# A change to a kernel

A Trainium2 kernel in raw Bass. Each change is traced through the code before it is run; then its result is given, and at the end why.

## The inputs

From the reference program:

~~~python
kernel_name = 'mk_audio_tower_d1_tok_audfeat512_r4_58e2a1'
~~~

The reference program's inputs, by name, type and shape:

~~~text
x: float32 [64, 750, 2]
L0_tok_W: float32 [256, 128]
L0_tok_b: float32 [128]
L0_tok_gamma: float32 [128]
L0_tok_beta: float32 [128]
L0_attn_W_dq: float32 [128, 64]
L0_attn_W_uq: float32 [64, 128]
L0_attn_W_qr: float32 [64, 16]
L0_attn_W_dkv: float32 [128, 85]
L0_attn_W_ukv: float32 [85, 256]
L0_attn_W_kr: float32 [128, 16]
L0_attn_W_o: float32 [128, 128]
L0_attn_q_ln_g: float32 [64]
L0_attn_q_ln_b: float32 [64]
L0_attn_kv_ln_g: float32 [85]
L0_attn_kv_ln_b: float32 [85]
L0_ffn_Wuz: float32 [256, 128]
L0_ffn_buz: float32 [256]
L0_ffn_Wwz: float32 [256, 256]
L0_ffn_bwz: float32 [256]
L0_ffn_Wur: float32 [256, 128]
L0_ffn_bur: float32 [256]
L0_ffn_Wwr: float32 [256, 256]
L0_ffn_bwr: float32 [256]
L0_ffn_Wu: float32 [256, 128]
L0_ffn_bu: float32 [256]
L0_ffn_Ww: float32 [256, 256]
L0_ffn_bw: float32 [256]
L0_ffn_Wo: float32 [128, 256]
L0_ffn_bo: float32 [128]
~~~

## The kernel

This version passes the check below. Parts that the changes do not touch are left out, as marked.

~~~python
from contextlib import ExitStack
import numpy as np
import concourse.bass as bass
from concourse import mybir
F32 = mybir.dt.float32
BF16 = mybir.dt.bfloat16
ALU = mybir.AluOpType
ACT = mybir.ActivationFunctionType
AX_X = mybir.AxisListType.X
B = 64
T = 10
NT = T // 2
D = 128
HEADS, DH, R = 8, 16, 2
HD = DH + R
QR = HEADS * R
DQ, DKV = D // 2, 2 * D // 3
H = 256
KC = H // 128
# ... lines 20 to 23 left out
LAT = 2 * DKV + QR
KVR = DKV + QR
TOKW = 0
# ... lines 27 to 38 stand in the diff
ROWS_KV = 112
WX = 0
WH = WX + 3 * H
WO = WH + 3 * KC * H
PACK_G = WO + KC * D
RG, ZG, CG = range(3)
GROUPS = [[0], [1, 2], [3, 4]]
XF = 2 * len(GROUPS[0]) + 1
KEYS = [[(0, 2)], [(0, 4)], [(0, 3), (3, 6)], [(0, 4), (4, 8)], [(0, 3), (3, 6), (6, 10)]]
# ... lines 48 to 54 stand in the diff
    ("xg_turn", 1), ("r_x", 1), ("c_x", 1), ("r", 2, 0), ("r", 2, 1), ("z_x", 1), ("z", 2), ("c", 2, 0), ("c", 2, 1),
    ("proj", 2), ("h1_turn", 2), ("lat", 2), ("c_turn", 2), ("k", 2), ("q", 2), ("v", 2), ("r", 3, 0), ("r", 3, 1),
# ... lines 57 to 61 left out
    ("c", 7, 1), ("mix", 4), ("h2", 4), ("xg_turn", 4), ("out", 2), ("r_x", 4),
    ("c_x", 4), ("r", 8, 0), ("r", 8, 1), ("z_x", 4), ("z", 8), ("c", 8, 0), ("c", 8, 1), ("out", 3), ("out", 4, 0),
# ... lines 64 to 70 stand in the diff
    ("h1T", 2), ("ckvT", 2), ("cqT", 2), ("k", 2), ("v", 2), ("exp", 2), ("tr", 3, 0), ("tr", 3, 1), ("tz", 3),
    ("tc", 3, 0), ("tc", 3, 1), ("onT", 2), ("xg", 2), ("h2h", 2), ("xgT", 2), ("ot", 0), ("tr", 4, 0), ("tr", 4, 1),
# ... lines 73 to 75 left out
    ("tc", 7, 1), ("exp", 4), ("onT", 4), ("xg", 4), ("h2h", 4), ("xgT", 4), ("ot", 2), ("tr", 8, 0), ("tr", 8, 1),
    ("tz", 8), ("tc", 8, 0), ("tc", 8, 1), ("ot", 3), ("ot", 4, 0), ("tr", 9, 0), ("tr", 9, 1), ("tz", 9),
# ... lines 78 to 90 stand in the diff
    ("reduce", 3, 0), ("prod", 3, 1), ("reduce", 3, 1), ("softmax", 3), ("rh", 5, 0), ("rh", 5, 1), ("keep", 5),
    ("move", 5, 0), ("hs", 5, 0), ("move", 5, 1), ("hs", 5, 1), ("pn", 3), ("stats_gru", 3), ("o", 1), ("rh", 6, 0),
# ... lines 93 to 95 left out
    ("stats_gru", 4), ("o", 2), ("rh", 8, 0), ("rh", 8, 1), ("keep", 8), ("move", 8, 0), ("hs", 8, 0), ("move", 8, 1),
    ("hs", 8, 1), ("o", 3), ("o", 4, 0), ("rh", 9, 0), ("rh", 9, 1), ("keep", 9), ("move", 9, 0), ("hs", 9, 0),
# ... lines 98 to 111 stand in the diff
        def bank(name):
            return ctx.enter_context(nc.psum_tensor(name, [128, 512], F32))
        def sem(name):
            return ctx.enter_context(nc.semaphore(name))
# ... lines 116 to 155 stand in the diff
        prod = sb("prod", [128, NT, T, HEADS, HD])
        sc = sb("sc", [128, NT, T, HEADS])
# ... lines 158 to 168 left out
        xgT = sb("xgT", [128, NT, D])
        stats = sb("stats", [128, NT, 5, 6])
# ... lines 171 to 177 stand in the diff
        move = sb("move", [128, KC, B])
        ot = sb("ot", [128, NT, D])
        o = sb("o", [128, NT, D])
        turn_ps = bank("turn_ps")
        mm_ps = bank("mm_ps")
        y_ps = bank("y_ps")
        r_ps = [bank(f"r{m}_ps") for m in range(KC)]
        z_ps = bank("z_ps")
        c_ps = [bank(f"c{m}_ps") for m in range(KC)]
        s_x_first = sem("s_x_first")
        s_x = sem("s_x")
        s_w_tok = sem("s_w_tok")
        s_wa = sem("s_wa")
# ... lines 191 to 197 stand in the diff
        s_zeros = sem("s_zeros")
        s_warm = sem("s_warm")
        s_ident = sem("s_ident")
        s_centre = sem("s_centre")
# ... lines 202 to 230 stand in the diff
        s_lat = sem("s_lat")
        s_cn = sem("s_cn")
        s_cT_ps = sem("s_cT_ps")
        s_cqT = sem("s_cqT")
# ... lines 235 to 264 left out
        s_tz = sem("s_tz")
        s_tc = sems("s_tc")
# ... lines 267 to 271 left out
        s_ot = sem("s_ot")
        s_o = sem("s_o")
        s_stored = sem("s_stored")
        block = ctx.enter_context(nc.Block())
# ... lines 276 to 286 stand in the diff
            return z_ps[:, m * 2 * B + (t % 2) * B:m * 2 * B + (t % 2 + 1) * B]
        def z_both(t):
            return z_ps[:, 0:4 * B].rearrange("p (m e b) -> p m e b", m=KC, e=2)[:, :, t % 2, :]
# ... lines 290 to 292 left out
        def span(g):
            return GROUPS[g][0], GROUPS[g][-1] + 1
# ... lines 295 to 303 left out
        def _(sp):
            sp.dma_start(x_sb[:, 0:XF * D], x[:, 0:XF * D]).then_inc(s_x_first, 16)
# ... lines 306 to 311 stand in the diff
                    sp.wait_ge(s_o, j + 1 if j < NT - 1 else j + 1 + par)
                    sp.dma_start(out[:, 2 * j + par, :], o[par * B:(par + 1) * B, j, :]).then_inc(s_stored, 16)
            sp.wait_ge(s_stored, 16 * T)
        @block.gpsimd
        def _(pool):
# ... lines 317 to 335 stand in the diff
                    pool.wait_ge(s_mv_tok, b)
                    nc.gpsimd.tensor_scalar(ve[:, a:b, 3], mv[:, a:b, 3, 1], 1.0, EPS_TOK, ALU.mult, ALU.add) \
                        .then_inc(s_ve_tok, 1)
# ... lines 339 to 356 stand in the diff
                    pool.wait_ge(s_eps_h, j + 1)
                    pool.wait_ge(s_mv_lat, 2 * b)
# ... lines 359 to 385 stand in the diff
                    pool.wait_ge(s_pn, j + 1)
                    weights = pn[:, j, lo:hi, :].rearrange("p s h -> p (s h)").unsqueeze(2) \
                        .broadcast_to([128, (hi - lo) * HEADS, DH])
                    nc.gpsimd.tensor_tensor(prod_v[:, j, lo:hi, :, :].rearrange("p s h d -> p (s h) d"),
                                            v[:, lo:hi, :].rearrange("p s (h d) -> p (s h) d", h=HEADS), weights,
                                            ALU.mult).then_inc(s_prod_v, 1)
# ... lines 392 to 398 left out
                if stage == "rstd_gru":
                    pool.wait_ge(s_mv_gru, j + 1)
                    nc.gpsimd.tensor_scalar(ve[:, j, 4:5], mv[:, j, 4, 1:2], 1.0, EPS, ALU.mult, ALU.add) \
                        .then_inc(s_ve_gru, 1)
                    pool.wait_ge(s_ve_gru, j + 1)
                    nc.gpsimd.tensor_tensor(rstd[:, j, 4:5], ve[:, j, 4:5], minus_half[:, 0:1], ALU.pow) \
                        .then_inc(s_rstd_gru, 1)
        @block.scalar
        def _(act):
# ... lines 408 to 417 stand in the diff
                    if j == 0:
                        nc.scalar.copy(xT[:, 0:XF * B], turn_ps[:, 0:XF * B]).then_inc(s_xT, 1)
                    else:
                        nc.scalar.copy(xT[:, XF * B:], c_ps[1][:, 0:(T + 1 - XF) * B]).then_inc(s_xT, 1)
# ... lines 422 to 426 left out
                if stage == "cqT":
# ... lines 428 to 436 stand in the diff
                    act.wait_ge(s_cT_ps, j + 1)
                    act.wait_ge(s_wkv, 16)
                    keys = turn_ps[0:KVR, n * D:2 * n * D].rearrange("p (t b) -> p t b", t=2 * n)
                    nc.scalar.activation(ckvT[:, 2 * a:2 * b, :, :],
                                         keys.unsqueeze(2).broadcast_to([KVR, 2 * n, 2, B]), ACT.Identity,
                                         bias=w_kv[0:KVR, GKV + 1:GKV + 2], scale=w_kv[0:KVR, GKV:GKV + 1]).then_inc(s_ckvT, 1)
                if stage == "prep_q":
                    a, b = TOKENS[j]
# ... lines 445 to 452 stand in the diff
                    act.wait_ge(s_wkv, 16)
                    nc.scalar.copy(dst[:, :, :, 0:DH],
                                   w_kv[0:KVR, 0:D].rearrange("p (h d) -> p h d", h=HEADS).unsqueeze(1)
                                   .broadcast_to([KVR, b - a, HEADS, DH])).then_inc(s_wkt, 1)
# ... lines 457 to 459 left out
                if stage == "k":
                    act.wait_ge(s_k_ps, j + 1)
                    nc.scalar.copy(k[:, 2 * j:2 * j + 2, :].rearrange("p s c -> p (s c)"),
                                   y_ps[:, 0:2 * HEADS * HD]).then_inc(s_k, 1)
                if stage == "v":
                    act.wait_ge(s_v_ps, j + 1)
                    nc.scalar.copy(v[:, 2 * j:2 * j + 2, :].rearrange("p s c -> p (s c)"),
                                   (y_ps if j else c_ps[0])[:, 0:2 * D]).then_inc(s_v, 1)
# ... lines 468 to 474 stand in the diff
                    nc.scalar.activation(p[:, j, 0:S, :], scm[:, j, 0:S, :], ACT.Exp, scale=SCALE).then_inc(s_p, 1)
                if stage == "onT":
                    act.wait_ge(s_onT_ps, j + 1)
                    nc.scalar.copy(onT[:, j, :], turn_ps[:, 0:D]).then_inc(s_onT, 1)
                if stage == "xg":
                    act.wait_ge(s_rstd_gru, j + 1)
# ... lines 481 to 487 left out
                if stage == "xgT":
                    act.wait_ge(s_xgT_ps, j + 1)
                    nc.scalar.activation(xgT[:, j, :], turn_ps[:, 0:D], ACT.Copy, bias=1.0).then_inc(s_xgT, 1)
# ... lines 491 to 507 stand in the diff
                        rows_ = slice(0, 2 * B)
# ... lines 509 to 515 stand in the diff
            def moments(s_stats, s_mv, rows_, done):
                for j, at, src in rows_:
                    nc.vector.bn_stats(stats[:, j, at, :], src).then_inc(s_stats, 1)
                for i, (j, at, src) in enumerate(rows_):
                    dve.wait_ge(s_stats, done + i + 1)
                    nc.vector.bn_aggr(mv[:, j, at, :], stats[:, j, at, :]).then_inc(s_mv, 1)
            def centred(dst, src, total, width):
                return nc.vector.scalar_tensor_tensor(out=dst, in0=total, scalar=-1.0 / width, in1=src, op0=ALU.mult,
                                                      op1=ALU.add)
            for stage, j, *part in DVE_ORDER:
                S = 2 * j + 2
                if stage == "prep_tok":
                    dve.wait_ge(s_w_tok, 16)
                    source = w_a[:, TOKW:TOKW + 2 * D].rearrange("p (e d) -> p e d", e=2)
                    nc.vector.tensor_reduce(tok_sum[:, :], source, AX_X, ALU.add).then_inc(s_prep_sum, 1)
# ... lines 531 to 540 stand in the diff
                        nc.vector.tensor_reduce(lat_sum[:, i:i + 1], c_ps[0][:, lo:lo + width], AX_X, ALU.add) \
                            .then_inc(s_lat_sum, 1)
                    nc.vector.tensor_copy(w_d[:, LKR:LAT], c_ps[0][:, LKR:LAT]).then_inc(s_lat_w, 1)
                    nc.vector.tensor_copy(w_d[:, LQ + DQ:LKV], c_ps[0][:, LQ + DQ:LKV]).then_inc(s_lat_w, 1)
# ... lines 545 to 548 left out
                if stage == "prep_out":
                    source = w_a[:, WOUT:WOUT + D]
                    dve.wait_ge(s_wa, 16)
                    nc.vector.tensor_reduce(out_sum[:, :], source, AX_X, ALU.add).then_inc(s_out_sum, 1)
                    dve.wait_ge(s_out_sum, 1)
                    nc.vector.tensor_scalar(w_o2[:, D:D + 1], out_sum[:, :], 1.0 / D, None, ALU.mult) \
                        .then_inc(s_out_w, 1)
# ... lines 556 to 581 stand in the diff
                    dve.wait_ge(s_lat, j + 1)
                    moments(s_stats_lat, s_mv_lat,
                            [(i, s, y_ps[:, (i - a) * LAT + lo:(i - a) * LAT + lo + width])
                             for i in range(a, b) for s, lo, width in ((0, LQ, DQ), (1, LKV, DKV))], 2 * a)
                if stage == "cn":
                    a, b = span(j)
                    n = b - a
                    dve.wait_ge(s_rstd_lat, j + 1)
                    lat = y_ps[:, 0:n * LAT].rearrange("p (j c) -> p j c", j=n)
                    nc.vector.tensor_tensor(cn[:, a:b, 0:2 * DKV].rearrange("p j (s c) -> p j s c", s=2),
# ... lines 592 to 597 stand in the diff
                if stage == "prod":
                    lo, hi = KEYS[j][part[0]]
# ... lines 600 to 604 left out
                if stage == "reduce":
                    lo, hi = KEYS[j][part[0]]
# ... lines 607 to 680 left out
        def _(pe):
            turn_free, mm_free, y_free = [], [], []
# ... lines 683 to 688 left out
            def halves(dst, weights, moving, start, stop):
                for c in range(2):
                    mm = nc.tensor.matmul(dst[c * 64:(c + 1) * 64, :], weights[:, c * 64:(c + 1) * 64], moving,
# ... lines 692 to 698 left out
            for stage, j, *part in PE_ORDER:
                if stage == "fill":
                    warm_up(j)
                if stage == "x_turn":
                    pe.wait_ge(*((s_x_first, 16) if j == 0 else (s_x, 16)))
                    lo, hi, dst = (0, XF, turn_ps) if j == 0 else (XF, T + 1, c_ps[1])
                    for c in range(lo, hi):
                        mm = nc.tensor.transpose(dst[:, (c - lo) * B:(c - lo + 1) * B], x_sb[:, c * D:(c + 1) * D],
                                                 ident[0:B, 0:B])
# ... lines 708 to 729 stand in the diff
                    nc.tensor.matmul(c_ps[0][:, 0:LAT], centre[:, 0:D], w_a[:, WD:WD + LAT], start=True, stop=True) \
                        .then_inc(s_lat_ps, 1)
# ... lines 732 to 746 stand in the diff
                    turn_free = [(s_h1T, j + 1)]
                if stage == "lat":
# ... lines 749 to 752 left out
                    for i in range(a, b):
                        mm = nc.tensor.matmul(y_ps[:, (i - a) * LAT:(i - a + 1) * LAT], h1T[:, i, :], w_d[:, :],
                                              start=True, stop=True)
                    mm.then_inc(s_lat, 1)
                    y_free = [(s_cn, 2 * (j + 1))]
                if stage == "c_turn":
                    a, b = span(j)
                    n = b - a
# ... lines 761 to 767 stand in the diff
                    turn_free = [(s_cqT, j + 1), (s_ckvT, j + 1)]
                if stage == "q":
                    wait_for(mm_free)
                    pe.wait_ge(s_cqT, group_of(j) + 1)
                    pe.wait_ge(s_rope_w, 1)
                    pe.wait_ge(s_wqt, 2 if j else 1)
                    for par in range(2):
                        rows_ = slice(par * B, (par + 1) * B)
                        mm = nc.tensor.matmul(mm_ps[rows_, 0:HEADS * HD], cqT[:, j, rows_], w_qt[:, 2 * j + par, :],
                                              start=True, stop=True)
                    mm.then_inc(s_q_ps, 1)
                    mm_free = [(s_prod, key_parts(j + 1))]
                if stage == "k":
# ... lines 781 to 783 left out
                    for par in range(2):
                        mm = nc.tensor.matmul(y_ps[:, par * HEADS * HD:(par + 1) * HEADS * HD], both_halves(j, par),
# ... lines 786 to 788 left out
                if stage == "v":
# ... lines 790 to 794 left out
                    for par in range(2):
                        mm = nc.tensor.matmul((y_ps if j else c_ps[0])[:, par * D:(par + 1) * D], both_halves(j, par),
# ... lines 797 to 829 left out
                if stage == "z_x":
# ... lines 831 to 835 left out
                    for m in range(KC):
                        mm = halves(z_ps[:, 2 * m * B:2 * (m + 1) * B], w_x(ZG, m), xgT[:, j, :], m == 0, j == 0)
                    if j == 0:
                        mm.then_inc(s_z_ps, 1)
                if stage == "c_x":
                    pe.wait_ge(s_xgT, j + 1)
                    pe.wait_ge(s_wx, 2)
                    for m in range(KC):
                        if j:
# ... lines 845 to 871 stand in the diff
                        if kc == KC - 1:
                            mm.then_inc(s_c_ps[m], 1)
                if stage == "out":
                    if j < NT - 1:
                        steps, rows_ = slice(2 * j, 2 * j + 2), slice(0, 2 * B)
                        wait_for(mm_free)
                    else:
# ... lines 879 to 886 stand in the diff
                                              w_o(kc), start=False, stop=(kc == KC - 1))
                    mm.then_inc(s_out_ps, 1)
                    mm_free = [(s_ot, j + 1)]
def kernel(**inputs):
# ... lines 891 to 893 left out
    def chunks(w):
        return w.reshape(-1, 128, w.shape[1]).transpose(1, 0, 2).reshape(128, -1)
    f, g = "L0_attn_", "L0_ffn_"
# ... lines 897 to 930 stand in the diff
    out = nc.dram_tensor("out", (B, T, D), F32, kind="ExternalOutput").ap()
# ... lines 932 to 934 left out
~~~

## The check

Each version is built for the chip and then run in the instruction-level simulator with its race detector on. The run must end, and the outputs must be finite and agree with the reference within bounds. A version can fail by a data race, a semaphore race, a deadlock, NaN or inf, wrong values, a read of memory that it has not written, or a refusal by the build. The simulator fills memory that was never written with NaN and refuses most reads of bytes that still belong to an earlier tile.

## Change 1, to the kernel above

~~~diff
--- before.py
+++ after.py
@@ -27,12 +27,14 @@
 WD = TOKW + 2 * D
 WOUT = WD + LAT
 PACK_A = WOUT + D
-WQR = D
-WQS = WQR + QR
-GQ = WQS + QR
-CS = GQ + 2
-PACK_Q = CS + 2 * T * QR
-ROWS_Q = 96
+GQ = D
+PACK_Q = GQ + 2
+RT = DQ
+PACK_R = RT + T * QR
+BO = D
+BG = 2 * D
+GAMMA = BG + 3 * H
+ROWS = GAMMA + 2 * D
 WROT = 2 * D
 GKV = WROT + T * QR
 PACK_KV = GKV + 2
@@ -48,7 +50,7 @@
 VALUES = [[(0, 2)], [(0, 2), (2, 4)], [(0, 3), (3, 6)], [(0, 4), (4, 8)], [(0, 5), (5, 10)]]
 TOKENS = [(0, 2), (2, T)]
 PE_ORDER = [
-    ("x_turn", 0), ("x_turn", 1), ("prep_lat", 0), ("proj", 0), ("h1_turn", 0), ("lat", 0), ("c_turn", 0),
+    ("affine", 0), ("x_turn", 0), ("proj", 0), ("x_turn", 1), ("prep_lat", 0), ("rope", 0), ("h1_turn", 0), ("lat", 0), ("c_turn", 0),
     ("prep_bias", 0), ("prep_bias", 1), ("k", 0), ("q", 0), ("v", 0), ("mix", 0), ("h2", 0), ("xg_turn", 0),
     ("proj", 1), ("h1_turn", 1), ("lat", 1), ("c_turn", 1), ("z_x", 0), ("c_x", 0), ("r_x", 0), ("k", 1), ("q", 1),
     ("v", 1), ("r", 1, 0), ("r", 1, 1), ("z", 1), ("c", 1, 0), ("c", 1, 1), ("mix", 1), ("h2", 1),
@@ -64,7 +66,7 @@
     ("r", 9, 0), ("r", 9, 1), ("z", 9), ("c", 9, 0), ("c", 9, 1), ("out", 4, 1),
 ]
 ACT_ORDER = [
-    ("xT", 0), ("xT", 1), ("prep_q", 0), ("prep_k", 0), ("h1T", 0), ("ckvT", 0), ("cqT", 0), ("k", 0), ("v", 0), ("wx", 0), ("wx", 1), ("prep_q", 1), ("prep_k", 1), ("exp", 0),
+    ("xT", 0), ("shift", 0), ("xT", 1), ("rope", 0), ("prep_q", 0), ("prep_k", 0), ("h1T", 0), ("ckvT", 0), ("cqT", 0), ("k", 0), ("v", 0), ("wx", 0), ("wx", 1), ("prep_q", 1), ("prep_k", 1), ("exp", 0),
     ("onT", 0), ("xg", 0), ("h2h", 0), ("xgT", 0), ("h1T", 1), ("ckvT", 1), ("cqT", 1), ("tz", 0), ("tc", 0, 0),
     ("tc", 0, 1), ("k", 1), ("v", 1), ("tr", 1, 0), ("tr", 1, 1), ("tz", 1), ("tc", 1, 0), ("tc", 1, 1), ("exp", 1),
     ("onT", 1), ("xg", 1), ("h2h", 1), ("xgT", 1), ("tr", 2, 0), ("tr", 2, 1), ("tz", 2), ("tc", 2, 0), ("tc", 2, 1),
@@ -78,13 +80,13 @@
     ("tc", 9, 0), ("tc", 9, 1), ("ot", 4, 1),
 ]
 DVE_ORDER = [
-    ("prep_tok", 0), ("stats_tok", 0), ("prep_lat", 0), ("hg", 0), ("h1", 0), ("stats_h1", 0), ("stats_lat", 0),
+    ("prep_tok", 0), ("prep_gain", 0), ("stats_tok", 0), ("prep_lat", 0), ("h1", 0), ("stats_h1", 0), ("stats_lat", 0),
     ("cn", 0), ("prep_out", 0), ("prod", 0, 0), ("reduce", 0, 0), ("softmax", 0), ("pn", 0), ("weigh", 0),
-    ("stats_gru", 0), ("stats_tok", 1), ("hg", 1), ("stats_h1", 1), ("stats_lat", 1), ("cn", 1), ("move", 0, 0),
+    ("stats_gru", 0), ("stats_tok", 1), ("h1", 1), ("stats_h1", 1), ("stats_lat", 1), ("cn", 1), ("move", 0, 0),
     ("hs", 0, 0), ("move", 0, 1), ("hs", 0, 1), ("prod", 1, 0), ("reduce", 1, 0), ("softmax", 1), ("rh", 1, 0),
     ("rh", 1, 1), ("keep", 1), ("move", 1, 0), ("hs", 1, 0), ("move", 1, 1), ("hs", 1, 1), ("pn", 1),
     ("stats_gru", 1), ("rh", 2, 0), ("rh", 2, 1), ("keep", 2), ("move", 2, 0), ("hs", 2, 0), ("move", 2, 1),
-    ("hs", 2, 1), ("stats_tok", 2), ("hg", 2), ("stats_h1", 2), ("stats_lat", 2), ("cn", 2), ("prod", 2, 0),
+    ("hs", 2, 1), ("stats_tok", 2), ("h1", 2), ("stats_h1", 2), ("stats_lat", 2), ("cn", 2), ("prod", 2, 0),
     ("reduce", 2, 0), ("prod", 2, 1), ("reduce", 2, 1), ("softmax", 2), ("rh", 3, 0), ("rh", 3, 1), ("keep", 3),
     ("move", 3, 0), ("hs", 3, 0), ("move", 3, 1), ("hs", 3, 1), ("pn", 2), ("stats_gru", 2), ("o", 0), ("rh", 4, 0),
     ("rh", 4, 1), ("keep", 4), ("move", 4, 0), ("hs", 4, 0), ("move", 4, 1), ("hs", 4, 1), ("prod", 3, 0),
@@ -98,14 +100,14 @@
     ("move", 9, 1), ("hs", 9, 1), ("o", 4, 1),
 ]
 POOL_ORDER = [
-    ("rstd_tok", 0), ("eps_h", 0), ("rstd_lat", 0), ("prep_rope", 0), ("scale", 0), ("scale", 1), ("scale", 2),
-    ("rstd_gru", 0), ("rstd_tok", 1), ("h1", 1), ("eps_h", 1), ("rstd_lat", 1), ("weigh", 1, 0), ("weigh", 1, 1), ("sum", 1),
-    ("rstd_gru", 1), ("rstd_tok", 2), ("h1", 2), ("eps_h", 2), ("rstd_lat", 2), ("weigh", 2, 0), ("weigh", 2, 1), ("sum", 2),
+    ("rstd_tok", 0), ("rstd_h1", 0), ("rstd_lat", 0),
+    ("rstd_gru", 0), ("rstd_tok", 1), ("rstd_h1", 1), ("rstd_lat", 1), ("weigh", 1, 0), ("weigh", 1, 1), ("sum", 1),
+    ("rstd_gru", 1), ("rstd_tok", 2), ("rstd_h1", 2), ("rstd_lat", 2), ("weigh", 2, 0), ("weigh", 2, 1), ("sum", 2),
     ("rstd_gru", 2), ("weigh", 3, 0), ("weigh", 3, 1), ("sum", 3), ("rstd_gru", 3), ("weigh", 4, 0), ("weigh", 4, 1),
     ("sum", 4), ("rstd_gru", 4),
 ]
 WARM = 5
-def audio_tower(nc, x, pack_a, pack_q, pack_kv, rows, affine, pack_g, out):
+def audio_tower(nc, x, pack_a, pack_q, pack_r, pack_kv, rows, pack_g, out):
     with ExitStack() as ctx:
         def sb(name, shape, dt=F32):
             return ctx.enter_context(nc.sbuf_tensor(name, shape, dt))
@@ -116,40 +118,37 @@
         def sems(name, n=KC):
             return [sem(f"{name}{i}") for i in range(n)]
         w_a = sb("w_a", [128, PACK_A])
-        w_q = sb("w_q", [ROWS_Q, PACK_Q])
+        w_q = sb("w_q", [DQ, PACK_Q])
+        w_r = sb("w_r", [QR, PACK_R])
         w_kv = sb("w_kv", [ROWS_KV, PACK_KV])
-        w_qt = sb("w_qt", [DKV, T, HEADS * HD])
+        w_qt = sb("w_qt", [DQ, T, HEADS * HD])
         w_kt = sb("w_kt", [KVR, T, HEADS * HD])
         w_g = sb("w_g", [128, PACK_G])
-        w_hs = sb("w_hs", [128, 3 * KC * H + KC * D])
         w_xs = sb("w_xs", [128, 3 * H])
-        w_tok = sb("w_tok", [128, 2, D])
+        w_tok = sb("w_tok", [128, 2, 2, D])
         w_d = sb("w_d", [128, LAT])
         w_o2 = sb("w_o2", [128, D + 1])
         ident = sb("ident", [128, D])
         centre = sb("centre", [128, D + 1])
-        rope_cos = sb("rope_cos", [DKV, T, QR])
-        rope_sin = sb("rope_sin", [DKV, T, QR])
-        row_b = sb("row_b", [2, 2 * D + 3 * H])
-        row_c = sb("row_c", [1, D])
-        gamma_b = sb("gamma_b", [128, 2 * D])
+        row_b = sb("row_b", [2, ROWS])
+        row_c = sb("row_c", [1, 2 * D])
         shift_b = sb("shift_b", [128, D])
         tok_sum = sb("tok_sum", [128, 2])
         row_sum = sb("row_sum", [1, 1])
         lat_sum = sb("lat_sum", [128, 2])
         out_sum = sb("out_sum", [128, 1])
         ones = sb("ones", [1, 128])
+        twos = sb("twos", [1, 128])
         mean_row = sb("mean_row", [2, 128])
         minus_half = sb("minus_half", [128, 6])
         zeros = sb("zeros", [128, 512], BF16)
         warm = sb("warm", [128, 1])
         x_sb = sb("x_sb", [B, (T + 1) * D])
         xT = sb("xT", [128, (T + 1) * B])
-        hg = sb("hg", [128, NT, D])
         h1 = sb("h1", [128, NT, D])
         h1T = sb("h1T", [128, NT, D])
         cn = sb("cn", [128, NT, LAT])
-        cqT = sb("cqT", [DKV, NT, D])
+        cqT = sb("cqT", [DQ, NT, D])
         ckvT = sb("ckvT", [KVR, T, 2, B])
         k = sb("k", [128, T, HEADS * HD])
         v = sb("v", [128, T, D])
@@ -171,7 +170,7 @@
         mv = sb("mv", [128, NT, 5, 2])
         ve = sb("ve", [128, NT, 5])
         rstd = sb("rstd", [128, NT, 5])
-        eps_h = sb("eps_h", [128, NT, 1])
+        eps_h = sb("rstd_h1", [128, NT, 1])
         hs = sb("hs", [128, KC, T, B])
         tc = sb("tc", [128, KC, B])
         rh = sb("rh", [128, KC, B])
@@ -191,7 +190,8 @@
         s_wq = sem("s_wq")
         s_wkv = sem("s_wkv")
         s_rows = sem("s_rows")
-        s_gamma = sem("s_gamma")
+        s_wr = sem("s_wr")
+        s_affine = sem("s_affine")
         s_wx_in = sem("s_wx_in")
         s_wh_in = sem("s_wh_in")
         s_const = sem("s_const")
@@ -202,29 +202,28 @@
         s_shift = sem("s_shift")
         s_prep_sum = sem("s_prep_sum")
         s_tok_w = sem("s_tok_w")
+        s_tok_wg = sem("s_tok_wg")
         s_lat_ps = sem("s_lat_ps")
         s_lat_sum = sem("s_lat_sum")
         s_lat_w = sem("s_lat_w")
         s_out_sum = sem("s_out_sum")
         s_out_mean = sem("s_out_mean")
         s_out_w = sem("s_out_w")
-        s_rope_parts = sem("s_rope_parts")
+        s_rope_ps = sem("s_rope_ps")
         s_rope_w = sem("s_rope_w")
         s_wqt = sem("s_wqt")
         s_wkt = sem("s_wkt")
         s_wx_ps = sem("s_wx_ps")
         s_wx = sem("s_wx")
-        s_scaled = sem("s_scaled")
         s_xT_ps = sem("s_xT_ps")
         s_xT = sem("s_xT")
         s_proj = sem("s_proj")
+        s_projg = sem("s_projg")
         s_stats_tok, s_stats_h1, s_stats_lat, s_stats_gru = (sem(f"s_stats_{n}") for n in ("tok", "h1", "lat", "gru"))
         s_mv_tok, s_mv_h1, s_mv_lat, s_mv_gru = (sem(f"s_mv_{n}") for n in ("tok", "h1", "lat", "gru"))
-        s_ve_tok, s_ve_lat, s_ve_gru = (sem(f"s_ve_{n}") for n in ("tok", "lat", "gru"))
-        s_rstd_tok, s_rstd_lat, s_rstd_gru = (sem(f"s_rstd_{n}") for n in ("tok", "lat", "gru"))
+        s_ve_tok, s_ve_h1, s_ve_lat, s_ve_gru = (sem(f"s_ve_{n}") for n in ("tok", "h1", "lat", "gru"))
+        s_rstd_tok, s_rstd_h1, s_rstd_lat, s_rstd_gru = (sem(f"s_rstd_{n}") for n in ("tok", "h1", "lat", "gru"))
         s_eps_h = sem("s_eps_h")
-        s_hg = sem("s_hg")
-        s_h1_first = sem("s_h1_first")
         s_h1 = sem("s_h1")
         s_h1T_ps = sem("s_h1T_ps")
         s_h1T = sem("s_h1T")
@@ -276,11 +275,10 @@
         def w_x(g, m):
             return w_xs[:, g * H + m * 128:g * H + (m + 1) * 128]
         def w_h(g, kc, m):
-            at = (g * KC + kc) * H + m * 128
-            return w_hs[:, at:at + 128]
+            at = WH + (g * KC + kc) * H + m * 128
+            return w_g[:, at:at + 128]
         def w_o(kc):
-            at = 3 * KC * H + kc * D
-            return w_hs[:, at:at + D]
+            return w_g[:, WO + kc * D:WO + (kc + 1) * D]
         def cols(ps, t):
             return ps[:, (t % 2) * B:(t % 2 + 1) * B]
         def z_cols(m, t):
@@ -306,6 +304,8 @@
             sp.dma_start(x_sb[:, XF * D:], x[:, XF * D:(T + 1) * D]).then_inc(s_x, 16)
             sp.dma_start(w_q[:, :], pack_q).then_inc(s_wq, 16)
             sp.dma_start(w_kv[:, :], pack_kv).then_inc(s_wkv, 16)
+            sp.wait_ge(s_wa, 16)
+            sp.dma_start(w_g[:, WX:WH], pack_g[:, WX:WH]).then_inc(s_wx_in, 16)
             sp.dma_start(w_g[:, WH:], pack_g[:, WH:]).then_inc(s_wh_in, 16)
             for j in range(NT):
                 for par in range(2):
@@ -317,19 +317,16 @@
             nc.gpsimd.memset(warm[:, :], 0.0).then_inc(s_warm, 1)
             nc.gpsimd.memset(ident[:, :], 0.0).then_inc(s_const, 1)
             nc.gpsimd.memset(ones[:, :], 1.0).then_inc(s_const, 1)
+            nc.gpsimd.memset(twos[:, :], 2.0).then_inc(s_const, 1)
             nc.gpsimd.memset(minus_half[:, :], -0.5).then_inc(s_const, 1)
             nc.gpsimd.memset(mean_row[:, :], 1.0 / D).then_inc(s_const, 1)
             nc.gpsimd.memset(centre[:, D:D + 1], 1.0 / D).then_inc(s_const, 1)
-            pool.wait_ge(s_const, 5)
+            pool.wait_ge(s_const, 6)
             nc.gpsimd.affine_select(out=ident[:, :], in_=ident[:, :], compare_op=ALU.not_equal, fill=1.0, base=0,
                                     pattern=[[-1, 128]], channel_multiplier=1).then_inc(s_ident, 1)
             pool.wait_ge(s_ident, 1)
             nc.gpsimd.tensor_scalar(centre[:, 0:D], ident[:, :], 1.0, -1.0 / D, ALU.mult, ALU.add) \
                 .then_inc(s_centre, 1)
-            pool.wait_ge(s_gamma, 16)
-            nc.gpsimd.tensor_scalar(shift_b[:, :], gamma_b[:, D:2 * D], 1.0, 0.5, ALU.mult, ALU.add) \
-                .then_inc(s_shift, 1)
-            pool.wait_ge(s_shift, 1)
             for stage, j, *part in POOL_ORDER:
                 if stage == "rstd_tok":
                     a, b = span(j)
@@ -339,18 +336,16 @@
                     pool.wait_ge(s_ve_tok, j + 1)
                     nc.gpsimd.tensor_tensor(rstd[:, a:b, 3], ve[:, a:b, 3], minus_half[:, 0:b - a], ALU.pow) \
                         .then_inc(s_rstd_tok, 1)
-                if stage == "h1":
-                    a, b = span(j)
-                    pool.wait_ge(s_hg, b)
-                    shifts = shift_b[:, :].unsqueeze(1).broadcast_to([128, b - a, D])
-                    nc.gpsimd.tensor_tensor(h1[:, a:b, :], hg[:, a:b, :], shifts, ALU.add).then_inc(s_h1, 1)
-                if stage == "eps_h":
+                if stage == "rstd_h1":
                     a, b = span(j)
                     pool.wait_ge(s_mv_h1, b)
                     nc.gpsimd.tensor_scalar(eps_h[:, a:b, 0], mv[:, a:b, 2, 1], EPS, EPS * EPS, ALU.mult, ALU.add) \
                         .then_inc(s_eps_h, 1)
                     nc.gpsimd.tensor_scalar(ve[:, a:b, 2], mv[:, a:b, 2, 1], 1.0, EPS, ALU.mult, ALU.add) \
-                        .then_inc(s_ve_lat, 1)
+                        .then_inc(s_ve_h1, 1)
+                    pool.wait_ge(s_ve_h1, j + 1)
+                    nc.gpsimd.tensor_tensor(rstd[:, a:b, 2], ve[:, a:b, 2], minus_half[:, 0:b - a], ALU.pow) \
+                        .then_inc(s_rstd_h1, 1)
                 if stage == "rstd_lat":
                     a, b = span(j)
                     n = b - a
@@ -359,27 +354,10 @@
                     nc.gpsimd.tensor_tensor(ve[:, a:b, 0:2], mv[:, a:b, 0:2, 1],
                                             eps_h[:, a:b, :].broadcast_to([128, n, 2]), ALU.add) \
                         .then_inc(s_ve_lat, 1)
-                    pool.wait_ge(s_ve_lat, 2 * (j + 1))
-                    half = minus_half[:, 0:3 * n].rearrange("p (j s) -> p j s", s=3)
-                    nc.gpsimd.tensor_tensor(rstd[:, a:b, 0:3], ve[:, a:b, 0:3], half, ALU.pow) \
+                    pool.wait_ge(s_ve_lat, j + 1)
+                    half = minus_half[:, 0:2 * n].rearrange("p (j s) -> p j s", s=2)
+                    nc.gpsimd.tensor_tensor(rstd[:, a:b, 0:2], ve[:, a:b, 0:2], half, ALU.pow) \
                         .then_inc(s_rstd_lat, 1)
-                if stage == "prep_rope":
-                    pool.wait_ge(s_wq, 16)
-                    for dst, at, i in ((rope_cos, WQR, 0), (rope_sin, WQS, 1)):
-                        weights = w_q[0:DKV, at:at + QR].unsqueeze(1).broadcast_to([DKV, T, QR])
-                        waves = w_q[0:DKV, CS + i * T * QR:CS + (i + 1) * T * QR].rearrange("p (t c) -> p t c", t=T)
-                        nc.gpsimd.tensor_tensor(dst[:, :, :], weights, waves, ALU.mult).then_inc(s_rope_parts, 1)
-                    pool.wait_ge(s_rope_parts, 2)
-                    nc.gpsimd.tensor_tensor(
-                        w_qt[:, :, :].rearrange("p t (h d) -> p (t h) d", h=HEADS)[:, :, DH:HD],
-                        rope_cos[:, :, :].rearrange("p t (h r) -> p (t h) r", h=HEADS),
-                        rope_sin[:, :, :].rearrange("p t (h r) -> p (t h) r", h=HEADS), ALU.add).then_inc(s_rope_w, 1)
-                if stage == "scale":
-                    lo, hi, factor = ((0, 2 * KC * H, 0.5), (2 * KC * H, 3 * KC * H, 0.25),
-                                      (3 * KC * H, 3 * KC * H + KC * D, 0.5))[j]
-                    pool.wait_ge(s_wh_in, 16)
-                    nc.gpsimd.tensor_scalar(w_hs[:, lo:hi], w_g[:, WH + lo:WH + hi], factor, 1.0, ALU.mult,
-                                            ALU.mult).then_inc(s_scaled, 1)
                 if stage == "weigh":
                     lo, hi = VALUES[j][part[0]]
                     pool.wait_ge(s_v, j + 1)
@@ -408,10 +386,9 @@
             act.dma_start(w_a[:, 0:WD], pack_a[:, 0:WD]).then_inc(s_w_tok, 16)
             act.dma_start(row_b[:, :], rows).then_inc(s_rows, 16)
             act.dma_start(w_a[:, WD:], pack_a[:, WD:]).then_inc(s_wa, 16)
-            act.dma_start(gamma_b[:, :], affine.broadcast_to([128, 2 * D])).then_inc(s_gamma, 16)
-            act.dma_start(w_g[:, WX:WH], pack_g[:, WX:WH]).then_inc(s_wx_in, 16)
             act.wait_ge(s_warm, 1)
             nc.scalar.activation(warm[:, :], warm[:, :], ACT.Tanh)
+            act.dma_start(w_r[:, :], pack_r).then_inc(s_wr, 16)
             for stage, j, *part in ACT_ORDER:
                 if stage == "xT":
                     act.wait_ge(s_xT_ps, j + 1)
@@ -428,9 +405,8 @@
                     a, b = span(j)
                     act.wait_ge(s_cT_ps, j + 1)
                     act.wait_ge(s_wq, 16)
-                    nc.scalar.activation(cqT[:, a:b, :].rearrange("p j c -> p (j c)"), turn_ps[0:DKV, 0:(b - a) * D],
-                                         ACT.Identity, bias=w_q[0:DKV, GQ + 1:GQ + 2],
-                                         scale=w_q[0:DKV, GQ:GQ + 1]).then_inc(s_cqT, 1)
+                    nc.scalar.activation(cqT[:, a:b, :].rearrange("p j c -> p (j c)"), turn_ps[0:DQ, 0:(b - a) * D],
+                                         ACT.Identity, bias=w_q[:, GQ + 1:GQ + 2], scale=w_q[:, GQ:GQ + 1]).then_inc(s_cqT, 1)
                 if stage == "ckvT":
                     a, b = span(j)
                     n = b - a
@@ -445,8 +421,15 @@
                     act.wait_ge(s_wq, 16)
                     nc.scalar.copy(
                         w_qt[:, a:b, :].rearrange("p t (h d) -> p t h d", h=HEADS)[:, :, :, 0:DH],
-                        w_q[0:DKV, 0:D].rearrange("p (h d) -> p h d", h=HEADS).unsqueeze(1)
-                        .broadcast_to([DKV, b - a, HEADS, DH])).then_inc(s_wqt, 1)
+                        w_q[:, 0:D].rearrange("p (h d) -> p h d", h=HEADS).unsqueeze(1)
+                        .broadcast_to([DQ, b - a, HEADS, DH])).then_inc(s_wqt, 1)
+                if stage == "rope":
+                    act.wait_ge(s_rope_ps, 1)
+                    nc.scalar.copy(w_qt[:, :, :].rearrange("p t (h d) -> p (t h) d", h=HEADS)[:, :, DH:HD],
+                                   c_ps[1][0:DQ, 0:T * QR].rearrange("p (g r) -> p g r", r=R)).then_inc(s_rope_w, 1)
+                if stage == "shift":
+                    act.wait_ge(s_affine, 1)
+                    nc.scalar.activation(shift_b[:, :], r_ps[0][:, D:2 * D], ACT.Copy, bias=0.5).then_inc(s_shift, 1)
                 if stage == "prep_k":
                     a, b = TOKENS[j]
                     dst = w_kt[:, a:b, :].rearrange("p t (h d) -> p t h d", h=HEADS)
@@ -468,7 +451,8 @@
                 if stage == "wx":
                     lo, hi = ((0, 2 * H), (2 * H, 3 * H))[j]
                     act.wait_ge(s_wx_ps, j + 1)
-                    nc.scalar.copy(w_xs[:, lo:hi], (z_ps, r_ps[0])[j][:, 0:hi - lo]).then_inc(s_wx, 1)
+                    nc.scalar.activation(w_xs[:, lo:hi], (z_ps, r_ps[0])[j][:, 0:hi - lo], ACT.Copy,
+                                         scale=(2.0, 4.0)[j]).then_inc(s_wx, 1)
                 if stage == "exp":
                     S = 2 * j + 2
                     act.wait_ge(s_scm, j + 1)
@@ -491,17 +475,17 @@
                 if stage == "tr":
                     m = part[0]
                     act.wait_ge(s_r_ps[m], j)
-                    nc.scalar.activation(cols(r_ps[m], j), cols(r_ps[m], j), ACT.Tanh, scale=0.5) \
+                    nc.scalar.activation(cols(r_ps[m], j), cols(r_ps[m], j), ACT.Tanh, scale=0.25) \
                         .then_inc(s_tr[m], 1)
                 if stage == "tz":
                     act.wait_ge(s_z_ps, j + 1)
-                    nc.scalar.activation(z_both(j), z_both(j), ACT.Tanh, scale=0.5).then_inc(s_tz, 1)
+                    nc.scalar.activation(z_both(j), z_both(j), ACT.Tanh, scale=0.25).then_inc(s_tz, 1)
                 if stage == "tc":
                     m = part[0]
                     act.wait_ge(s_c_ps[m], j + 1)
                     if j:
                         act.wait_ge(s_move[m], j)
-                    nc.scalar.activation(tc[:, m, :], cols(c_ps[m], j), ACT.Tanh).then_inc(s_tc[m], 1)
+                    nc.scalar.activation(tc[:, m, :], cols(c_ps[m], j), ACT.Tanh, scale=0.25).then_inc(s_tc[m], 1)
                 if stage == "ot":
                     if j < NT - 1:
                         act.wait_ge(s_out_ps, j + 1)
@@ -509,7 +493,7 @@
                     else:
                         act.wait_ge(s_out_ps, NT + part[0])
                         rows_ = slice(part[0] * B, (part[0] + 1) * B)
-                    nc.scalar.activation(ot[rows_, j, :], mm_ps[rows_, 0:D], ACT.Tanh, scale=0.5).then_inc(s_ot, 1)
+                    nc.scalar.activation(ot[rows_, j, :], mm_ps[rows_, 0:D], ACT.Tanh, scale=0.25).then_inc(s_ot, 1)
         @block.vector
         def _(dve):
             nc.vector.memset(zeros[:, :], 0.0).then_inc(s_zeros, 1)
@@ -531,10 +515,17 @@
                     dve.wait_ge(s_rows, 16)
                     nc.vector.tensor_reduce(row_sum[:, :], row_b[0:1, 0:D], AX_X, ALU.add).then_inc(s_prep_sum, 1)
                     dve.wait_ge(s_prep_sum, 1)
-                    centred(w_tok[:, :, :], source, tok_sum[:, :].unsqueeze(2).broadcast_to([128, 2, D]), D) \
+                    centred(w_tok[:, :, 0, :], source, tok_sum[:, :].unsqueeze(2).broadcast_to([128, 2, D]), D) \
                         .then_inc(s_tok_w, 1)
                     dve.wait_ge(s_prep_sum, 2)
-                    centred(row_c[:, :], row_b[0:1, 0:D], row_sum[:, :].broadcast_to([1, D]), D).then_inc(s_tok_w, 1)
+                    centred(row_c[:, 0:D], row_b[0:1, 0:D], row_sum[:, :].broadcast_to([1, D]), D).then_inc(s_tok_w, 1)
+                if stage == "prep_gain":
+                    dve.wait_ge(s_tok_w, 2)
+                    dve.wait_ge(s_affine, 1)
+                    nc.vector.tensor_tensor(w_tok[:, :, 1, :], r_ps[0][:, 0:D].unsqueeze(1).broadcast_to([128, 2, D]),
+                                            w_tok[:, :, 0, :], ALU.mult).then_inc(s_tok_wg, 1)
+                    nc.vector.tensor_tensor(row_c[:, D:2 * D], row_c[:, 0:D], row_b[0:1, GAMMA:GAMMA + D], ALU.mult) \
+                        .then_inc(s_tok_wg, 1)
                 if stage == "prep_lat":
                     dve.wait_ge(s_lat_ps, 1)
                     for i, (lo, width) in enumerate(((LQ, DQ), (LKV, DKV))):
@@ -556,26 +547,22 @@
                     centred(w_o2[:, 0:D], source, out_sum[:, :].broadcast_to([128, D]), D).then_inc(s_out_w, 1)
                 if stage == "stats_tok":
                     a, b = span(j)
-                    dve.wait_ge(s_proj, j + 1)
-                    moments(s_stats_tok, s_mv_tok, [(i, 3, mm_ps[:, (i - a) * D:(i - a + 1) * D]) for i in range(a, b)],
-                            a)
-                if stage == "hg":
+                    dve.wait_ge(*((s_projg, j + 1) if j else (s_proj, 1)))
+                    moments(s_stats_tok, s_mv_tok, [(i, 3, mm_ps[:, 2 * (i - a) * D:(2 * (i - a) + 1) * D])
+                                                       for i in range(a, b)], a)
+                if stage == "h1":
                     a, b = span(j)
                     dve.wait_ge(s_rstd_tok, j + 1)
-                    dve.wait_ge(s_gamma, 16)
+                    dve.wait_ge(s_projg, j + 1)
+                    dve.wait_ge(s_shift, 1)
                     for i in range(a, b):
-                        nc.vector.scalar_tensor_tensor(out=hg[:, i, :], in0=mm_ps[:, (i - a) * D:(i - a + 1) * D],
-                                                       scalar=rstd[:, i, 3:4], in1=gamma_b[:, 0:D], op0=ALU.mult,
-                                                       op1=ALU.mult).then_inc(s_hg, 1)
-                if stage == "h1":
-                    a, b = span(j)
-                    dve.wait_ge(s_hg, b)
-                    dve.wait_ge(s_shift, 1)
-                    shifts = shift_b[:, :].unsqueeze(1).broadcast_to([128, b - a, D])
-                    nc.vector.tensor_tensor(h1[:, a:b, :], hg[:, a:b, :], shifts, ALU.add).then_inc(s_h1_first, 1)
+                        at = (2 * (i - a) + 1) * D
+                        nc.vector.scalar_tensor_tensor(out=h1[:, i, :], in0=mm_ps[:, at:at + D],
+                                                       scalar=rstd[:, i, 3:4], in1=shift_b[:, :], op0=ALU.mult,
+                                                       op1=ALU.add).then_inc(s_h1, 1)
                 if stage == "stats_h1":
                     a, b = span(j)
-                    dve.wait_ge(*((s_h1, j) if j else (s_h1_first, 1)))
+                    dve.wait_ge(s_h1, b)
                     moments(s_stats_h1, s_mv_h1, [(i, 2, h1[:, i, :]) for i in range(a, b)], a)
                 if stage == "stats_lat":
                     a, b = span(j)
@@ -592,6 +579,7 @@
                                             lat[:, :, 0:2 * DKV].rearrange("p j (s c) -> p j s c", s=2),
                                             rstd[:, a:b, 0:2].unsqueeze(3).broadcast_to([128, n, 2, DKV]),
                                             ALU.mult).then_inc(s_cn, 1)
+                    dve.wait_ge(s_rstd_h1, j + 1)
                     nc.vector.tensor_tensor(cn[:, a:b, LKR:LAT], lat[:, :, LKR:LAT],
                                             rstd[:, a:b, 2:3].broadcast_to([128, n, QR]), ALU.mult) \
                         .then_inc(s_cn, 1)
@@ -708,22 +696,45 @@
                     mm.then_inc(s_xT_ps, 1)
                     if j == 0:
                         turn_free = [(s_xT, 1)]
+                if stage == "affine":
+                    pe.wait_ge(s_rows, 16)
+                    pe.wait_ge(s_const, 2)
+                    nc.tensor.matmul(r_ps[0][:, 0:2 * D], ones[:, :], row_b[0:1, GAMMA:GAMMA + 2 * D], start=True,
+                                     stop=True).then_inc(s_affine, 1)
                 if stage == "proj":
                     a, b = span(j)
                     wait_for(mm_free)
-                    pe.wait_ge(s_xT, 1 if j == 0 else 2)
-                    pe.wait_ge(s_tok_w, 1)
-                    for i in range(a, b):
-                        dst = mm_ps[:, (i - a) * D:(i - a + 1) * D]
-                        for e in range(2):
-                            at = (2 * i + e) * B
-                            nc.tensor.matmul(dst, xT[:, at:at + 2 * B], w_tok[:, e, :], start=(e == 0), stop=False)
-                        if j == 0:
-                            pe.wait_ge(s_tok_w, 2)
-                            pe.wait_ge(s_const, 5)
-                        mm = nc.tensor.matmul(dst, ones[:, :], row_c[:, :], start=False, stop=True)
-                    mm.then_inc(s_proj, 1)
-                    mm_free = [(s_hg, b)]
+                    pe.wait_ge(s_tok_w, 2)
+                    if j == 0:
+                        for gain, done in ((0, s_proj), (1, s_projg)):
+                            if gain:
+                                pe.wait_ge(s_tok_wg, 2)
+                            dst = mm_ps[:, gain * D:(gain + 1) * D]
+                            nc.tensor.matmul(dst, ones[:, :], row_c[:, gain * D:(gain + 1) * D], start=True, stop=False)
+                            pe.wait_ge(s_xT, 1)
+                            for e in range(2):
+                                mm = nc.tensor.matmul(dst, xT[:, e * B:(e + 2) * B], w_tok[:, e, gain, :], start=False,
+                                                      stop=(e == 1))
+                            mm.then_inc(done, 1)
+                    else:
+                        pe.wait_ge(s_tok_wg, 2)
+                        for i in range(a, b):
+                            dst = mm_ps[:, 2 * (i - a) * D:2 * (i - a + 1) * D]
+                            nc.tensor.matmul(dst, ones[:, :], row_c[:, :], start=True, stop=False)
+                            pe.wait_ge(s_xT, 2)
+                            for e in range(2):
+                                at = (2 * i + e) * B
+                                mm = nc.tensor.matmul(dst, xT[:, at:at + 2 * B],
+                                                      w_tok[:, e, :, :].rearrange("p g d -> p (g d)"), start=False,
+                                                      stop=(e == 1))
+                            if i == b - 1:
+                                mm.then_inc(s_projg, 1)
+                    mm_free = [(s_h1, b), (s_mv_tok, b)]
+                if stage == "rope":
+                    pe.wait_ge(s_wr, 16)
+                    pe.wait_ge(s_xT, 2)
+                    nc.tensor.matmul(c_ps[1][0:DQ, 0:T * QR], w_r[:, 0:DQ], w_r[:, RT:RT + T * QR], start=True,
+                                     stop=True).then_inc(s_rope_ps, 1)
                 if stage == "prep_lat":
                     pe.wait_ge(s_wa, 16)
                     pe.wait_ge(s_centre, 1)
@@ -732,15 +743,18 @@
                 if stage == "prep_bias":
                     pe.wait_ge(s_wx_in, 16)
                     pe.wait_ge(s_rows, 16)
+                    if j == 1:
+                        pe.wait_ge(s_tok_wg, 1)
+                        pe.wait_ge(s_shift, 1)
                     lo, hi = ((0, 2 * H), (2 * H, 3 * H))[j]
                     dst = (z_ps, r_ps[0])[j][:, 0:hi - lo]
                     nc.tensor.matmul(dst, centre[:, 0:D], w_g[:, WX + lo:WX + hi], start=True, stop=False)
-                    nc.tensor.matmul(dst, mean_row[:, :], row_b[:, 2 * D + lo:2 * D + hi], start=False, stop=True) \
+                    nc.tensor.matmul(dst, mean_row[:, :], row_b[:, BG + lo:BG + hi], start=False, stop=True) \
                         .then_inc(s_wx_ps, 1)
                 if stage == "h1_turn":
                     a, b = span(j)
                     wait_for(turn_free)
-                    pe.wait_ge(*((s_h1, j) if j else (s_h1_first, 1)))
+                    pe.wait_ge(s_h1, b)
                     for i in range(a, b):
                         mm = nc.tensor.transpose(turn_ps[:, (i - a) * D:(i - a + 1) * D], h1[:, i, :], ident[:, :])
                     mm.then_inc(s_h1T_ps, 1)
@@ -761,7 +775,7 @@
                     wait_for(turn_free)
                     pe.wait_ge(s_cn, 2 * (j + 1))
                     for i in range(n):
-                        nc.tensor.transpose(turn_ps[0:DKV, i * D:(i + 1) * D], cn[:, a + i, 0:DKV], ident[:, :])
+                        nc.tensor.transpose(turn_ps[0:DQ, i * D:(i + 1) * D], cn[:, a + i, 0:DQ], ident[:, :])
                         mm = nc.tensor.transpose(turn_ps[0:KVR, (n + i) * D:(n + i + 1) * D], cn[:, a + i, DKV:LAT],
                                                  ident[:, :])
                     mm.then_inc(s_cT_ps, 1)
@@ -845,27 +859,30 @@
                             pe.wait_ge(s_tc[m], 2 * j)
                         elif m == 0:
                             pe.wait_ge(s_v, 1)
+                        else:
+                            pe.wait_ge(s_rope_w, 1)
                         mm = halves(c_ps[m][:, 0:2 * B], w_x(CG, m), xgT[:, j, :], True, j == 0)
                         if j == 0:
                             mm.then_inc(s_c_ps[m], 1)
                 if stage == "r":
                     kc = part[0]
-                    pe.wait_ge(s_scaled, 1)
+                    pe.wait_ge(s_wh_in, 16)
                     pe.wait_ge(s_hs[kc], j)
                     for m in range(KC):
                         mm = halves(cols(r_ps[m], j), w_h(RG, kc, m), hs[:, kc, j - 1, :], False, kc == KC - 1)
                         if kc == KC - 1:
                             mm.then_inc(s_r_ps[m], 1)
                 if stage == "z":
-                    pe.wait_ge(s_scaled, 1)
+                    pe.wait_ge(s_wh_in, 16)
                     for kc in range(KC):
                         pe.wait_ge(s_hs[kc], j)
+                    for kc in range(KC):
                         for m in range(KC):
                             mm = halves(z_cols(m, j), w_h(ZG, kc, m), hs[:, kc, j - 1, :], False, kc == KC - 1)
                     mm.then_inc(s_z_ps, 1)
                 if stage == "c":
                     kc = part[0]
-                    pe.wait_ge(s_scaled, 2)
+                    pe.wait_ge(s_wh_in, 16)
                     pe.wait_ge(s_rh[kc], j)
                     for m in range(KC):
                         mm = halves(cols(c_ps[m], j), w_h(CG, kc, m), rh[:, kc, :], False, kc == KC - 1)
@@ -879,8 +896,8 @@
                         steps, rows_ = slice(2 * j + part[0], 2 * j + part[0] + 1), slice(part[0] * B, (part[0] + 1) * B)
                         if part[0] == 0:
                             wait_for(mm_free)
-                    nc.tensor.matmul(mm_ps[rows_, 0:D], ones[:, rows_], row_b[0:1, D:2 * D], start=True, stop=False)
-                    pe.wait_ge(s_scaled, 3)
+                    nc.tensor.matmul(mm_ps[rows_, 0:D], twos[:, rows_], row_b[0:1, BO:BO + D], start=True, stop=False)
+                    pe.wait_ge(s_wh_in, 16)
                     for kc in range(KC):
                         pe.wait_ge(s_hs[kc], steps.stop)
                         mm = nc.tensor.matmul(mm_ps[rows_, 0:D], hs[:, kc, steps, :].rearrange("p s b -> p (s b)"),
@@ -897,34 +914,29 @@
     pad = np.zeros((D, DKV - DQ), np.float32)
     pack_a = np.concatenate([chunks(a["L0_tok_W"]), a[f + "W_dq"], pad, a[f + "W_dkv"], a[f + "W_kr"],
                              a[f + "W_o"].T], 1)
-    w_qr = a[f + "W_qr"].reshape(DQ, HEADS, R)
-    swapped = w_qr[:, :, ::-1].reshape(DQ, QR)
-    pack_q = np.concatenate([a[f + "W_uq"], w_qr.reshape(DQ, QR), swapped, a[f + "q_ln_g"][:, None],
-                             a[f + "q_ln_b"][:, None]], 1)
+    pack_q = np.concatenate([a[f + "W_uq"], a[f + "q_ln_g"][:, None], a[f + "q_ln_b"][:, None]], 1)
     time = np.arange(T, dtype=np.float32)
     cos, sin = np.cos(time), np.sin(time)
     turns = np.zeros((HEADS, R, T, HEADS, R), np.float32)
     for h in range(HEADS):
         turns[h, 0, :, h, 0], turns[h, 0, :, h, 1] = cos, sin
         turns[h, 1, :, h, 0], turns[h, 1, :, h, 1] = -sin, cos
+    turns = turns.reshape(QR, T * QR)
+    pack_r = np.concatenate([a[f + "W_qr"].T, turns], 1)
     pack_kv = np.zeros((ROWS_KV, PACK_KV), np.float32)
     pack_kv[0:DKV, 0:2 * D] = a[f + "W_ukv"]
-    pack_kv[DKV:KVR, WROT:GKV] = turns.reshape(QR, T * QR)
+    pack_kv[DKV:KVR, WROT:GKV] = turns
     pack_kv[0:DKV, GKV] = a[f + "kv_ln_g"]
     pack_kv[DKV:KVR, GKV] = 1.0
     pack_kv[0:DKV, GKV + 1] = a[f + "kv_ln_b"]
-    rows = np.zeros((2, 2 * D + 3 * H), np.float32)
-    rows[0] = np.concatenate([a["L0_tok_b"], a[g + "bo"]] + [a[g + n] for n in ("bur", "buz", "bu")])
-    rows[1, 2 * D:] = np.concatenate([a[g + n] for n in ("bwr", "bwz", "bw")])
-    affine = np.concatenate([a["L0_tok_gamma"], a["L0_tok_beta"]])[None]
+    rows = np.zeros((2, ROWS), np.float32)
+    rows[0] = np.concatenate([a["L0_tok_b"]] + [a[g + n] for n in ("bo", "bur", "buz", "bu")] +
+                             [a["L0_tok_gamma"], a["L0_tok_beta"]])
+    rows[1, BG:GAMMA] = np.concatenate([a[g + n] for n in ("bwr", "bwz", "bw")])
     pack_g = np.concatenate([a[g + n].T for n in ("Wur", "Wuz", "Wu")] +
                             [chunks(a[g + n].T) for n in ("Wwr", "Wwz", "Ww", "Wo")], 1)
-    waves = np.stack([np.repeat(cos[:, None], QR, 1), sin[:, None] * np.tile(np.array([-1, 1], np.float32), HEADS)])
-    waves = np.broadcast_to(waves.astype(np.float32).reshape(1, -1), (DQ, 2 * T * QR))
-    pack_q = np.concatenate([pack_q, waves], 1)
-    pack_q = np.concatenate([pack_q, np.zeros((ROWS_Q - DQ, PACK_Q), np.float32)], 0)
-    arrays = {"x": a["x"].reshape(B, -1), "pack_a": pack_a, "pack_q": pack_q, "pack_kv": pack_kv, "rows": rows,
-              "affine": affine, "pack_g": pack_g}
+    arrays = {"x": a["x"].reshape(B, -1), "pack_a": pack_a, "pack_q": pack_q, "pack_r": pack_r, "pack_kv": pack_kv,
+              "rows": rows, "pack_g": pack_g}
     arrays = {n: np.ascontiguousarray(w) for n, w in arrays.items()}
     nc = bacc.Bacc("TRN2", target_bir_lowering=False, num_devices=1)
     args = [nc.dram_tensor(n, w.shape, mybir.dt.from_np(w.dtype), kind="ExternalInput").ap() for n, w in arrays.items()]
~~~

### Trace

1. The diff in order.
   - Constants: PACK_Q=130, RT=64, PACK_R=224, BO=128, BG=256, GAMMA=1024, ROWS=1280.
   - PE_ORDER gains "affine" and "rope", and moves "proj",0 before "x_turn",1. ACT_ORDER gains "shift" and "rope". DVE_ORDER gains "prep_gain" and drops "hg". POOL_ORDER drops "prep_rope", "scale" and "h1", and "eps_h" becomes "rstd_h1".
   - Buffers: w_r, twos, a four-dimensional w_tok and a wider row_c are added. w_hs, hg, gamma_b and the rope buffers go. cqT and w_qt shrink to 64 rows.
   - Semaphores: s_wr, s_affine, s_tok_wg, s_rope_ps, s_projg, s_ve_h1 and s_rstd_h1 are added. s_gamma, s_scaled, s_hg, s_h1_first and s_rope_parts go.
   - w_h and w_o read w_g directly, and the tanh scales become 0.25.
   - The first-part w_g load moves to SP.
   - New PSUM uses: r_ps[0] for affine, c_ps[1] for rope, and gain columns in mm_ps.
   - Host packing follows.

2. Shapes and arguments. pack_q is W_uq (64x128) plus two columns, so [64,130] fits w_q. pack_r is W_qr.T (16x64) plus turns (16x160), so [16,224]. rows is 128+128+768+256=1280 wide. The dictionary order x, pack_a, pack_q, pack_r, pack_kv, rows, pack_g matches the signature, so the host side agrees.

3. Scaling. Formerly the r and z weights were halved, c quartered and out halved. With raw weights the r and z sums are 2x, matched by `scale=(2.0, 4.0)[j]` on w_xs and tanh 0.25 in place of 0.5. The c sum is 4x, with 0.25 in place of 1. The output uses `twos` for the bias and 0.25 in place of 0.5. All four balance.

4. Rope. W_qr @ turns gives q0·cos−q1·sin and q0·sin+q1·cos, in (t,h,r) columns. `rearrange("p (g r) -> p g r", r=R)` gives g=80, which matches `(t h)`=80. Does c_ps[1] still hold x? PE waits `s_xT, 2`, which follows the ACT copy. Later `c_x` with m=1 waits `s_rope_w, 1`. K=16 and M=64 are legal.

5. Start-up cycles. PE affine needs s_rows and `s_const, 2`. Pool raises s_const for ident, ones, twos and so on; the second increment belongs to `ones`, and each instruction completes only when all eight cores have signalled. x_turn 0 leads to ACT xT 0, then shift on s_affine. DVE prep_tok raises s_tok_w to 2, and prep_gain needs s_affine. PE proj 0 needs s_tok_w 2, s_xT 1 and s_tok_wg 2. Every producer precedes its waiter and none waits back on proj, so no cycle forms. SP's `s_wa` wait depends only on an ACT DMA.

6. Constants under weaker waits. `twos` is read by PE in "out" with no direct s_const wait above 2. Pool waits `s_const, 6` before ident and centre, and PE's prep_lat waits `s_centre, 1`. That orders twos and mean_row before their readers.

7. Pool and cn. rstd_h1 raises s_ve_h1 once per group, and its `pow` waits j+1. rstd_lat now raises s_ve_lat once per group, and its wait is j+1 to match. The widest `half` is 4 of 6 columns. cn waits s_rstd_lat and, for column 2, `dve.wait_ge(s_rstd_h1, j + 1)`. Columns 0, 1 and 2 each have their writer.

8. h1 counts. s_h1 rises once per i: 1, 3, 5 after the three groups, and stats_h1 and h1_turn wait b = 1, 3, 5. mm_free is `(s_h1, b), (s_mv_tok, b)`. Whether the unprinted mix or h2 lines use s_h1 cannot be seen.

9. Later projections. For group 1, i=1 writes mm_ps 0:256 and i=2 writes 256:512, exactly one bank. The second start=True clears bits, not data, and the first sum is finished. stats_tok reads 0:128 and 256:384; h1 reads 128:256 and 384:512. stats_tok waits `s_projg, j + 1`, raised after the last i, so PE is done with the bank.

10. The first projection differs. With gain=0, PE writes mm_ps[:, 0:128] and does `mm.then_inc(done, 1)` on s_proj. With gain=1 it waits `s_tok_wg, 2` and writes mm_ps[:, 128:256]. DVE's stats_tok at j=0 waits only `(s_proj, 1)` and runs bn_stats on mm_ps[:, 0:128]. Is anything between that bn_stats and the gain=1 matmuls? prep_gain precedes stats_tok in DVE_ORDER, so s_tok_wg=2 can stand before stats_tok even starts. PE waits on neither s_stats_tok nor s_mv_tok before the gain=1 writes; mm_free with s_mv_tok is set only afterwards. The DVE read and the PE writes are therefore unordered, and their releases fall at nearly the same time: s_proj frees the read while PE goes straight on to three more matmuls.

11. Are disjoint columns enough? mm_ps is `[128, 512]` F32, 2 KiB per partition, so both column ranges lie in one bank, on all four quadrants. The Trainium skill's PSUM page states that a TensorE write and a VectorE read on one bank and quadrant collide even at disjoint columns, raising an error and giving the reader wrong data. The bytes are disjoint, so a purely byte-wise detector would not object; a bank-wise one would.

12. A second pair in r_ps[0]. Affine fills columns 0:256. ACT's shift reads columns 128:256 after s_affine. DVE's prep_gain reads columns 0:128 after s_tok_w 2 and s_affine. Neither waits on the other. The same page counts ScalarE-read with VectorE-read of one bank as a collision. Timing decides here, since shift follows xT 0 and prep_gain follows prep_tok.

13. Overwrite of r_ps[0]: prep_bias 1 waits `s_tok_wg, 1` and `s_shift, 1`. The first s_tok_wg increment is the instruction that reads PSUM, so both readers are finished.

14. Operands. prep_gain and the new h1 each take one PSUM tensor and one SBUF tensor, which VectorE allows. The moved z waits only hoist `s_hs[kc]`; r(j,1) already waited for s_hs[1] ahead of z in queue order.

15. Weighing. Arithmetic, counts and shapes close. What remains is two unordered same-bank pairs: the PE write against the DVE read in mm_ps during proj 0, close to certain in time, and the ACT read against the DVE read in r_ps[0], possible. The likely first report is a PSUM bank conflict on mm_ps between the gain matmul and bn_stats. The doubt is whether the detector judges PSUM by bank or by bytes; by bytes the version would pass.

Verdict before the run: it fails with a data race (chance of passing: 42 in 100).

### Result

The version failed with a data race.

~~~text
PsumBankConflict: PSUM bank conflict (core 0): Activation READ(r0_ps) and the earlier DVE READ(r0_ps) both use PSUM bank 3, partitions 0-31, and nothing orders them: the earlier instruction is DVE instruction #6 and engine Activation is only synchronized with DVE instructions through #1.
Prior Instruction I-462 : DVE TensorTensor wait:S[s_affine]>=1 out=[dt.float32@w_tok_set+128:[[512, 128], [256, 2], [1, 128]]] in=[dt.float32@r0_ps_set:[[512, 128], [0, 2], [1, 128]], dt.float32@w_tok_set:[[512, 128], [256, 2], [1, 128]]] op=AluOpType.mult  update:S[s_tok_wg]++1
Current Instruction I-200 : ACT Activation wait:S[s_affine]>=1 out=[dt.float32@shift_b_set:[[128, 128], [1, 128]]] in=[dt.float32@r0_ps_set+128:[[512, 128], [1, 128]], 0.5, 1, 0] func=ActivationFunctionType.Copy  update:S[s_shift]++1
~~~

## Trying a fix

Step 12 found it: I-462, DVE instruction #6, is `prep_gain`; I-200 is `shift`. Both share only `s_affine`, so Activation knows DVE through #1 while reading bank 3. `shift` must wait for the first `s_tok_wg`. Steps 10 and 11's `mm_ps` pair needs `s_stats_tok` before the gain matmuls.

~~~diff
--- before.py
+++ after.py
@@ -430,4 +430,5 @@
                 if stage == "shift":
                     act.wait_ge(s_affine, 1)
+                    act.wait_ge(s_tok_wg, 1)
                     nc.scalar.activation(shift_b[:, :], r_ps[0][:, D:2 * D], ACT.Copy, bias=0.5).then_inc(s_shift, 1)
                 if stage == "prep_k":
@@ -709,4 +710,5 @@
                         for gain, done in ((0, s_proj), (1, s_projg)):
                             if gain:
+                                pe.wait_ge(s_stats_tok, 1)
                                 pe.wait_ge(s_tok_wg, 2)
                             dst = mm_ps[:, gain * D:(gain + 1) * D]
~~~

The first `s_tok_wg` increment comes from the PSUM reader itself, and the first `s_stats_tok` from group 0's only `bn_stats`, so both pairs become ordered. No cycle forms: `prep_gain` needs only earlier PE and DVE work, and `stats_tok` needs only `s_proj`. The remaining risk is a second bank conflict or count fault in the left-out lines, hidden because the run stopped early. Chance of passing: 82 in 100.

The patched version passed the check.

The pass confirms that the two hunks together satisfy the check; the patched version was not run on a chip. It cures the reported pair. No run tested the `s_stats_tok` hunk alone. The forecast's "only earlier PE and DVE work" is false: `prep_gain` also rests on two DMAs, through `s_rows` and `s_w_tok`, and on Pool's memset of `ones`, through the `s_const` wait of the affine matmul. None of these waits on `shift` or on the gain matmuls, so still no cycle forms.

## Why change 1 failed

The rule goes by bank and 32-partition quadrant, reads against reads included: the Trainium skill's PSUM page states it, and the check applies it to two reads.

Before the change gamma and beta went through no PSUM bank. They came by DMA into `gamma_b` in SBUF, and Pool made `shift_b` from it.

A chip would be harmed if the two reads overlapped in time: the same page measured an error and wrong data for ScalarE read with VectorE read.

The trace in hindsight. The verdict before the run was right, but it put another pair first; step 12 holds the reported one.

Step 12's "Timing decides here" is false for the check: the message says that "nothing orders them". Step 15's "The likely first report is a PSUM bank conflict on mm_ps" is false: the report is on r0_ps, which step 15 ranked only "possible".

The result settles the doubt in steps 11 and 15: disjoint columns of one bank are flagged.

The mm_ps pair of step 10 stands in the printed lines of the failing version: the gain matmuls wait for `s_tok_wg`, not for `s_stats_tok` or `s_mv_tok`. No run reported it. The patched version orders it with `pe.wait_ge(s_stats_tok, 1)`.

Step 8 rested partly on left-out lines and said so.

To carry over. When a change lets two engines access one PSUM bank in the same 32-partition quadrant, be it to read or to write, check that semaphore waits order the two accesses against each other, since a shared wait on the producer does not and disjoint columns do not help.
